# A change to a kernel

A Trainium2 kernel in raw Bass. Each change is traced through the code before it is run; then its result is given, and at the end why.

## The inputs

From the reference program:

~~~python
kernel_name = 'mk_gnn_ffn_d1_gnn_r8_d2da37'
~~~

The reference program's inputs, by name, type and shape:

~~~text
x: float32 [6250, 256]
src: int32 [200000]
dst: int32 [200000]
L0_gnn_W1: float32 [256, 256]
L0_gnn_b1: float32 [256]
L0_gnn_W2: float32 [256, 256]
L0_gnn_b2: float32 [256]
L0_gnn_W3: float32 [256, 256]
L0_gnn_b3: float32 [256]
L0_ffn_attention_mask: float32 [8, 1, 1, 512]
L0_ffn_wr: float32 [256, 1]
L0_ffn_br: float32 [1]
L0_ffn_w1: float32 [256, 1024]
L0_ffn_b1: float32 [1024]
L0_ffn_w2: float32 [1024, 256]
L0_ffn_b2: float32 [256]
~~~

## The kernel

This version passes the check below. Parts that the changes do not touch are left out, as marked.

~~~python
from contextlib import ExitStack
import numpy as np
import concourse.bass as bass
from concourse import mybir
ALU = mybir.AluOpType
ACT = mybir.ActivationFunctionType
AX = mybir.AxisListType
F32 = mybir.dt.float32
F16 = mybir.dt.float16
I32 = mybir.dt.int32
RED = bass.bass_isa.ReduceOp
P = 128
D = 256
HALVES = D // P
N = 6250
TILES = -(-N // P)
NP = TILES * P
LAST = N - (TILES - 1) * P
E = 200000
EJ = 13
ET = P * EJ
EFULL = E // (EJ * P)
EREST = E - EFULL * EJ * P
W = 16
HW = W // 2
WB = HW * TILES
WC = 2 * WB
WINDOWS = NP // W
WP = 98
WG = WINDOWS // WP
BLK = 448
BLOCKS = NP // BLK
PAIRS = BLOCKS // 2
BW = BLK // W
GW = P // W
HG = GW // 2
PT = 4
PAIR = 2
SETS = 2
GROUP_KEYS = P * TILES
KC = 7
CHUNKS = TILES // KC
PAD = 8191
HID = 4 * D
HM = HID // P
KEEP = max(1, int(0.5 * N)) - 1
# ... lines 47 to 52 stand in the diff
CHOICE_STEPS = 6 + 1 + 31 * 3 + 1
def build(nc, x, src, dst, gw, gb, wr, br, w1, b1, w2, b2, out):
    ctx = ExitStack()
    with ctx:
        def sb(name, shape, dt):
            return ctx.enter_context(nc.sbuf_tensor(name, shape, dt))
        def sem(name):
            return ctx.enter_context(nc.semaphore(name))
        adj = nc.dram_tensor("adj", (BLOCKS, P, TILES * BLK), F16, kind="Internal").ap()
        tile_ends = nc.dram_tensor("tile_ends", (2, ET), F32, kind="Internal").ap()
        dinv_dram = nc.dram_tensor("dinv_dram", (TILES, P), F32, kind="Internal").ap()
        turned_xn = nc.dram_tensor("turned_xn", (PAIRS, P, 2 * BLK * HALVES), F32, kind="Internal").ap()
        big_a = sb("big_a", [P, TILES * D], F32)
# ... lines 66 to 72 stand in the diff
        ident = sb("ident", [P, P], F32)
        ones = sb("ones", [P, P], F32)
        ones16 = sb("ones16", [P, P], F16)
        peaks = sb("peaks", [P, TILES], F32)
# ... lines 77 to 83 stand in the diff
                    big_b[:].rearrange("p (s d) -> p s d", s=TILES)]
        chunk = big_b[:].rearrange("p (c k d) -> p c k d", c=CHUNKS, k=KC)
        nodes = big_a[:].rearrange("p (t d) -> p t d", t=TILES)
        c_init = sem("c_init")
        with nc.Block() as block:
# ... lines 89 to 95 left out
            def _(dve):
                dve.memset(ones[:], 1.0)
                dve.memset(ones16[:], 1.0)
            @block.sync
            def _(sp):
                s = sem("s_weights")
                for l in range(3):
# ... lines 103 to 115 stand in the diff
        def sb(name, shape, dt):
            return ctx.enter_context(nc.sbuf_tensor(name, shape, dt))
        def ps(name, shape, dt):
            return ctx.enter_context(nc.psum_tensor(name, shape, dt))
        tmp = feat_all[:].rearrange("p t d -> p (t d)")
        dst_i = tmp[:, 0:ET].bitcast(I32)
        src_i = tmp[:, ET:2 * ET].bitcast(I32)
        dst_f = tmp[:, 2 * ET:3 * ET]
        key_r = tmp[:, 3 * ET:4 * ET]
        slo_r = tmp[:, 4 * ET:5 * ET]
        low_b = tmp[:, 5 * ET:6 * ET]
        high_b = tmp[:, 6 * ET:7 * ET]
        spare = lambda i: big_a[:, i * ET:(i + 1) * ET]
        scratch, iota_i, up, down = spare(0), spare(1).bitcast(I32), spare(2), spare(3)
        at = [0]
        def space(n):
            at[0] += n
            return row_space[:, at[0] - n:at[0]]
        key_t = space(ET)
        slo_t = space(ET)
        ohi = space(SETS * PT * WC // 2).bitcast(F16).rearrange("p (s n) -> p s n", s=SETS)
        olo = space(SETS * PT * P // 2).bitcast(F16).rearrange("p (s n) -> p s n", s=SETS)
        xs = space(PT7 * D).rearrange("p (t d) -> p t d", t=PT7)
        normed = space(D)
        turned = space(D)
        root_pair = sb("root_pair", [P, 2 * BLK], F32)
        moments = sb("moments", [P, 4], F32)
        junk = sb("junk", [P, D], F32)
        total, minus_mean, spread_of, rstd = (moments[:, i:i + 1] for i in range(4))
        eps_sb = sb("eps", [P, 1], F32)
        absw = spare(5)[:, 0:HALVES * D].rearrange("p (f d) -> p f d", f=HALVES)
        iota16 = sb("iota16", [P, WC], F16)
# ... lines 148 to 153 left out
        zeros16 = sb("zeros16", [P, BLK], F16)
        place = sb("place", [P, 2 * P - W], F16)
        spread = sb("spread", [P, 2, TILES + WB], F16)
        e_pad, e_rows, e_dve, e_pool, e_ends, e_rt, e_tr = (sem(n) for n in (
            "e_pad", "e_rows", "e_dve", "e_pool", "e_ends", "e_roundtrip", "e_transposed"))
        e_zero, e_colsum = sem("e_zero"), sem("e_colsum")
        e_bc, e_table, e_tload = sem("e_bc"), sem("e_table"), sem("e_tload")
        with ExitStack() as c2:
            tp = [c2.enter_context(nc.psum_tensor(f"tp{i}", [P, 4, P], F32)) for i in range(8)]
            with nc.Block() as block:
                @block.gpsimd
                def _(pool):
                    pool.iota(iota_i, pattern=[[1, ET]], base=0, channel_multiplier=0).then_inc(e_pool, 1)
                    pool.iota(thr_i[:, 0, :], pattern=[[W, WG]], base=0, channel_multiplier=W * WG).then_inc(e_pool, 1)
                    pool.iota(thr_i[:, 1, :], pattern=[[W, WG]], base=W, channel_multiplier=W * WG).then_inc(e_pool, 1)
# ... lines 169 to 171 left out
                    pool.memset(big_b[:].bitcast(F32), 0.0).then_inc(e_zero, 1)
                    pool.memset(xs, 0.0).then_inc(e_zero, 1)
# ... lines 174 to 177 left out
                    pool.affine_select(out=place[0:W], in_=place[0:W], compare_op=ALU.not_equal, fill=1.0,
                                       base=P - W, pattern=[[-1, 2 * P - W]], channel_multiplier=1).then_inc(e_pool, 1)
# ... lines 180 to 184 left out
                def _(sp):
# ... lines 186 to 195 left out
                    sp.dma_start(low_b, tile_ends[0:1, :].broadcast_to([P, ET])).then_inc(e_bc, 16)
                    sp.dma_start(high_b, tile_ends[1:2, :].broadcast_to([P, ET])).then_inc(e_bc, 16)
# ... lines 198 to 201 left out
                def _(dve):
# ... lines 203 to 220 left out
                    done(dve.scalar_tensor_tensor(key_r, dst_f, float(TILES), slo_r.bitcast(I32), ALU.mult, ALU.add))
# ... lines 222 to 230 left out
                    for g in range(WG):
                        done(dve.scalar_tensor_tensor(scratch[0:WP], high_b[0:WP], thr[:, 0, g:g + 1], down[0:WP],
                                                      ALU.is_ge, ALU.mult))
                        done(dve.tensor_reduce(found[:, 0, g:g + 1], scratch[0:WP], AX.X, ALU.max))
                        done(dve.scalar_tensor_tensor(scratch[0:WP], low_b[0:WP], thr[:, 1, g:g + 1], up[0:WP],
                                                      ALU.is_lt, ALU.mult))
                        done(dve.tensor_reduce(found[:, 1, g:g + 1], scratch[0:WP], AX.X, ALU.max))
                    done(dve.tensor_scalar(found[:, 0, :], found[:, 0, :], -1.0, float(ET), ALU.mult, ALU.add))
# ... lines 239 to 241 left out
                    done(dve.scalar_tensor_tensor(absw, gw_sb[:, 0], -1.0, gw_sb[:, 0], ALU.mult, ALU.max))
                    dve.wait_ge(e_colsum, 1)
                    done(dve.tensor_reduce(small[:, 1:2], tp[0][:, 0:2, :].rearrange("p k n -> p (k n)"), AX.X, ALU.max))
                    done(dve.tensor_scalar(small[:, 1:2], small[:, 1:2], 1.01 * D ** 0.5, None, ALU.mult))
                @block.tensor
                def _(pe):
# ... lines 248 to 258 left out
                    for f in range(HALVES):
                        mm = pe.matmul(tp[0][:, 0:2, :].rearrange("p k n -> p (k n)"), ones[:], absw[:, f], start=f == 0,
                                       stop=f == HALVES - 1)
                    mm.then_inc(e_colsum, 1)
        pw = [ps(f"pw{i}", [P, 2, 512], F32) for i in range(2)]
        pd, pc, px, ph = (ps(n, [P, 512], F32) for n in ("degrees", "roots_by_node", "turned_x", "product"))
        hot, used, win, evac, passed, deg, degout, free, based = (sem(n) for n in (
            "hot", "used", "win", "evac", "passed", "deg", "degout", "free", "based"))
        stored, x_in, x_tail, cols, cols_out = (sem(n) for n in (
            "stored", "x_tiles_in", "x_tail", "cols", "cols_out"))
        moment, l_root, l_cent, l_rec, l_n, l_t, l_o, l_mm, l_h = (sem(n) for n in (
            "moment", "l_root", "l_centred", "l_reciprocal", "l_normed", "l_turned", "l_stationary", "l_product", "l_h"))
        def in_table(e, t):
            return nc.s_assert_within(t, 0, ET - PT, skip_runtime_bounds_check_because=
                                      "ranges hold edge tiles up to the first of padding only, far from the table's end")
        def load_ranges(e, group):
            regs = [e.alloc_register(f"range{i}_{nc.next_id()}") for i in range(2 * GW)]
            e.reg_load(regs, ranges[0:1, bass.ds(group * 2 * GW, 2 * GW)])
            return regs
        with nc.Block() as block:
            @block.vector
            def _(dve):
                item = dve.alloc_register("item")
                dve.reg_mov(item, 0)
                last = [dve.alloc_register(f"last{i}") for i in range(SETS)]
                for register in last:
                    dve.reg_mov(register, 0)
                with dve.Fori(0, TILES) as group:
                    regs = load_ranges(dve, group)
                    dve.tensor_scalar(key_t, key_t, float(GROUP_KEYS), None, ALU.subtract).then_inc(based, 1)
                    dve.wait_ge(based, group + 1)
                    dve.sem_inc(passed, 1)
                    for u in range(GW):
                        with dve.Fori(regs[2 * u], regs[2 * u + 1], PT) as t:
                            t = in_table(dve, t)
                            for i in range(0, PT, PAIR):
                                n = dve.snap(dve.snap(last[u % SETS]) + (i + PAIR))
                                dve.wait_ge(used, n)
                                dve.tensor_tensor(olo[:, u % SETS, i * P:(i + PAIR) * P].rearrange("p (i n) -> p i n", i=PAIR),
                                                  iota16[:, 0:P].unsqueeze(1).broadcast_to([P, PAIR, P]),
                                                  slo_t[:, bass.ds(t + i, PAIR)].unsqueeze(2).broadcast_to([P, PAIR, P]),
                                                  ALU.is_equal)
                                for j in range(i, i + PAIR):
                                    dve.tensor_scalar(ohi[:, u % SETS, j * WC:(j + 1) * WC], iota16[:],
                                                      key_t[:, bass.ds(t + j, 1)], float(-u * WC),
                                                      ALU.subtract, ALU.is_equal).then_inc(hot, 1)
                            dve.reg_add(item, item, PT)
                            dve.reg_mov(last[u % SETS], item)
                    dve.wait_ge(l_root, group + 1)
                    dve.reciprocal(rstd, rstd).then_inc(l_rec, 1)
                    dve.wait_ge(hot, dve.snap(item))
                    dve.sem_inc(passed, 1)
            @block.tensor
            def _(pe):
                pe.sem_inc(used, PT)
                item = pe.alloc_register("pitem")
                pe.reg_mov(item, 0)
                def windows(group, regs, half):
                    for u in range(half * HG, half * HG + HG):
                        b = u % 2
                        own = pe.snap(group * -1 + TILES)
                        pe.wait_ge(evac, group * GW + u + 1)
# ... lines 321 to 341 left out
                def by_node():
# ... lines 343 to 345 left out
                    mm.then_inc(cols, 1)
                def turn(g):
                    pe.wait_ge(l_n, g + 1)
# ... lines 349 to 367 left out
                with pe.Fori(0, PAIRS) as pair:
                    with pe.Fori(0, KC // 2) as g:
                        group = pe.snap(pair * KC + g)
# ... lines 371 to 375 left out
                    group = pe.snap(pair * KC + KC // 2)
                    regs = load_ranges(pe, group)
                    windows(group, regs, 0)
                    degrees(1, KC - 1)
                    turn(group)
                    start_degrees(pe.snap(pair * 2))
                    by_node()
                    windows(group, regs, 1)
                    degrees(0, 0)
                    product(group)
                    with pe.Fori(0, KC // 2) as g:
                        group = pe.snap(pair * KC + KC // 2 + 1 + g)
                        regs = load_ranges(pe, group)
                        for half in range(2):
                            windows(group, regs, half)
                            degrees(0, g * 2 + 1 + half)
                            extra[half](group)
                    start_degrees(pe.snap(pair * 2 + 1))
                with pe.Fori(0, CHUNKS) as q:
# ... lines 395 to 400 left out
            def _(act):
                act.sem_inc(evac, 2)
                act.sem_inc(degout, 1)
                act.sem_inc(l_n, 1)
                act.preload_act_table(ACT.Sqrt)
                def out_windows(par, column, window, between):
                    for u in range(HG):
                        act.wait_ge(win, window + (u + 1))
                        act.activation(blocks16[par][:, :, bass.ds(column + u * W, W)]
# ... lines 410 to 413 left out
                def out_product(g):
                    act.wait_ge(l_mm, g + 1)
                    act.activation(feat_all[:, bass.ds(g, 1), :].rearrange("p o d -> p (o d)"), ph[:, 0:D],
                                   ACT.Copy).then_inc(l_h, 1)
                def put(g):
                    act.wait_ge(l_t, g + 1)
# ... lines 420 to 427 stand in the diff
                    act.activation(minus_mean, total, ACT.Copy, scale=-1.0 / D).then_inc(moment, 1)
                def squares_x(g, i):
                    act.wait_ge(moment, g * 3 + 2)
                    act.sem_inc(passed, 1)
                    act.activation(junk[:], tile_of_x(i), ACT.Square, bias=minus_mean,
# ... lines 433 to 435 left out
                    act.activation(rstd, spread_of, ACT.Sqrt, bias=eps_sb[:], scale=1.0 / D).then_inc(l_root, 1)
                def centre_x(i):
                    act.activation(normed, tile_of_x(i), ACT.Identity, bias=minus_mean).then_inc(l_cent, 1)
                def scale_x(g):
# ... lines 440 to 448 stand in the diff
                        lambda: put(group), lambda: root_x(group), lambda: centre_x(i), lambda: scale_x(group)))
                def out_degrees(b, half):
                    act.wait_ge(deg, b * CHUNKS + CHUNKS)
                    act.activation(root_pair[:, half * BLK:(half + 1) * BLK], pd[:, 0:BLK], ACT.Sqrt,
                                   scale=1.0 / ASCALE).then_inc(degout, 1)
                def out_by_node(pair):
                    act.wait_ge(cols, pair + 1)
                    act.activation(root_col[:, bass.ds(pair * PT7, PT7)], pc[:, 0:PT7], ACT.Copy).then_inc(cols_out, 1)
                def begin(b):
                    act.wait_ge(free, b + 1)
                    act.sem_inc(passed, 1)
                with act.Fori(0, PAIRS) as pair:
# ... lines 461 to 477 stand in the diff
                put(TILES)
                out_degrees(BLOCKS, 1)
                out_product(TILES + 1)
                out_by_node(PAIRS)
# ... lines 482 to 514 stand in the diff
            return ctx.enter_context(nc.sbuf_tensor(f"{name}{l}", shape, F32))
        def ps(name):
            return ctx.enter_context(nc.psum_tensor(f"{name}{l}", [P, 512], F32))
        ap = [[ps(f"agg{par}_{f}_") for f in range(HALVES)] for par in range(2)]
        hp = [ps(f"next{i}_") for i in range(2)]
        tmp = sb("tmp", [P, HALVES, BLK])
        fresh = sb("fresh", [P, HALVES, 2 * BLK])
        a_in = [sem(f"a_in{l}_{k}") for k in range(CHUNKS)]
        a_used, a_passed, a_scaled, a_out = (sem(f"{n}{l}") for n in ("a_used", "a_passed", "a_scaled", "a_out"))
        g_mm, g_h, g_peak = (sem(f"{n}{l}") for n in ("g_product", "g_h", "g_peak"))
        m_v, m_p, m_hi, m_lo = (sem(f"{n}{l}") for n in ("m_max", "m_all", "m_hi", "m_lo"))
        pmax, amax, scale, unscale = (small[:, i:i + 1] for i in range(4))
        expo = smalli[:, 0:1]
        h32 = feat.rearrange("p t d -> p (t d)")
        if l == 0:
            factor = sb("factor", [P, TILES])
            by_tile = ctx.enter_context(nc.sbuf_tensor("by_tile", [TILES, P], F32))
# ... lines 532 to 544 stand in the diff
            def _(sp):
                def fetch(b):
                    for k in range(CHUNKS):
                        if not isinstance(b, int) or b > 0:
                            sp.wait_ge(a_used, b * CHUNKS - CHUNKS + k + 1 if isinstance(b, int)
                                       else sp.snap(b * CHUNKS - CHUNKS + k + 1, min_val=1))
                            sp.sem_inc(a_passed, 1)
                        sp.dma_start(chunk[:, k].rearrange("p k d -> p (k d)"),
                                     adj[bass.ds(b, 1), :, k * KC * BLK:(k + 1) * KC * BLK]
                                     .rearrange("o p n -> (o p) n")).then_inc(a_in[k], 16)
                def store(p):
                    sp.wait_ge(n_o, p * PT7 + PT7 + 1)
                    sp.sem_inc(a_passed, 1)
                    sp.dma_start(turned_xn[bass.ds(p, 1)].rearrange("o p n -> (o p) n"),
                                 xt.rearrange("p f n -> p (f n)")).then_inc(n_st, 16)
                    sp.wait_ge(n_st, p * 16 + 16)
                    sp.sem_inc(x_free, 1)
                fetch(0)
                if l == 0:
                    sp.wait_ge(d_turned, 2)
                    sp.dma_start(dinv_dram, by_tile[:]).then_inc(d_row, 16)
                    sp.wait_ge(d_row, 16)
                    sp.dma_start(dinv_row, dinv_dram.rearrange("(o t) p -> o (t p)", o=1).broadcast_to([P, NP])).then_inc(d_row, 16)
                if not last:
                    with sp.Fori(1, BLOCKS) as b:
# ... lines 570 to 576 stand in the diff
                    sp.wait_ge(x_pad, 1)
                    sp.dma_start(feat[0:LAST, TILES - 1, :], x[full:N, :]).then_inc(x_in, 16)
                    fetch(1)
                    fetch(2)
                    with sp.Fori(1, PAIRS - 1) as p:
                        fetch(sp.snap(p * 2 + 1))
                        fetch(sp.snap(p * 2 + 2))
                        store(sp.snap(p - 1))
                    fetch(BLOCKS - 1)
                    store(PAIRS - 2)
                    store(PAIRS - 1)
            @block.tensor
            def _(pe):
                pe.sem_inc(g_mm, 1)
                if last:
                    pe.sem_inc(n_t, 1)
                def aggregate(b, par, first=False):
                    pe.wait_ge(a_scaled, b * HALVES + 2)
                    for k in range(TILES):
                        if k % KC == 0:
                            pe.wait_ge(a_in[k // KC], b * 16 + 16)
# ... lines 598 to 600 left out
                        for f in range(HALVES):
                            for q in range(2):
                                mm = pe.matmul(ap[par][f][:, 0:BLK], hh[:, q, k * D + f * P:k * D + (f + 1) * P],
                                               chunk[:, k // KC, k % KC, :], start=(k == 0 and q == 0),
                                               stop=(k == TILES - 1 and q == 1))
                        if k % KC == KC - 1:
                            mm.then_inc(a_used, 1)
                def onward(p):
                    pe.wait_ge(a_out, p * 2 * HALVES + 2 * HALVES + HALVES)
                    for i in range(PT7):
# ... lines 611 to 613 left out
                        for f in range(HALVES):
# ... lines 615 to 621 left out
                def turn_xn(p):
                    pe.wait_ge(own, p * OWN + 3 * PT7 + 2 + 1)
                    for i in range(PT7):
                        pe.wait_ge(n_o, p * PT7 + max(i - 1, 0) + 1)
                        for f in range(HALVES):
                            mm = pe.transpose(xp[i % 2][:, f * P:(f + 1) * P], xn[:, i, f * P:(f + 1) * P], ident[:])
                        mm.then_inc(n_t, 1)
# ... lines 629 to 651 left out
            def _(dve):
                dve.sem_inc(a_scaled, 2 * HALVES)
                dve.sem_inc(g_h, 1)
                dve.sem_inc(g_peak, 1)
# ... lines 656 to 658 left out
                if l == 0:
                    dve.sem_inc(m_v, 1)
# ... lines 661 to 669 left out
                dve.tensor_scalar(unscale, expo.bitcast(F32), 2.0 ** -13 / ASCALE, None, ALU.mult).then_inc(m_v, 1)
                dve.wait_ge(m_v, 5)
                if l == 0:
                    dve.tensor_scalar(factor[:], dinv_col, scale, None, ALU.mult).then_inc(m_v, 1)
# ... lines 674 to 688 left out
                if last:
                    dve.sem_inc(own, 1)
                    dve.wait_ge(m_lo, len(PIECES))
                    dve.memset(feat[:, TILES - 1, :], 0.0).then_inc(x_pad, 1)
                def scaled(b, par):
                    dve.wait_ge(a_used, b * CHUNKS + CHUNKS)
                    for f in range(HALVES):
                        dve.wait_ge(a_out, b * HALVES + f + 1)
                        dve.tensor_tensor(tmp[:, f], ap[par][f][:, 0:BLK], dinv_row[:, bass.ds(b * BLK, BLK)],
                                          ALU.mult).then_inc(a_scaled, 1)
                def next_h(p):
                    for i in range(PT7):
                        t = p * PT7 + i if isinstance(p, int) else dve.snap(p * PT7 + i)
                        dve.wait_ge(g_mm, t + 2)
                        dve.tensor_reduce(peaks[:, bass.ds(t, 1)], hp[i % 2][:, 0:D], AX.X, ALU.max,
                                          apply_absolute_value=True).then_inc(g_peak, 1)
                        dve.tensor_scalar(feat[:, bass.ds(t, 1), :].rearrange("p o d -> p (o d)"), hp[i % 2][:, 0:D],
                                          dinv_col[:, bass.ds(t, 1)], None, ALU.mult).then_inc(g_h, 1)
                def next_x(p):
                    base = 1
                    for i in range(PT7):
                        t = p * PT7 + i if isinstance(p, int) else dve.snap(p * PT7 + i)
                        tile = feat[:, bass.ds(t, 1), :].rearrange("p o d -> p (o d)")
# ... lines 712 to 714 left out
                    dve.sem_inc(a_passed, 1)
                    for i in range(PT7):
                        t = p * PT7 + i if isinstance(p, int) else dve.snap(p * PT7 + i)
                        dve.bn_stats(stats[:, i, :], feat[:, bass.ds(t, 1), :].rearrange("p o d -> p (o d)")).then_inc(own, 1)
                    dve.wait_ge(own, p * OWN + PT7 + base)
                    dve.sem_inc(a_passed, 1)
                    for i in range(PT7):
                        dve.bn_aggr(aggr[:, i, :], stats[:, i, :]).then_inc(own, 1)
                    dve.wait_ge(own, p * OWN + 2 * PT7 + base)
                    dve.tensor_scalar(rstd[:], aggr[:, :, 1], EPS, None, ALU.add).then_inc(own, 1)
                    dve.wait_ge(root, p + 1)
                    dve.reciprocal(rstd[:], rstd[:]).then_inc(own, 1)
                    dve.wait_ge(own, p * OWN + 2 * PT7 + 2 + base)
                    dve.wait_ge(n_t, p * PT7 + 1)
                    for i in range(PT7):
                        t = p * PT7 + i if isinstance(p, int) else dve.snap(p * PT7 + i)
                        dve.tensor_scalar(xn[:, i], feat[:, bass.ds(t, 1), :].rearrange("p o d -> p (o d)"),
                                          aggr[:, i, 0:1], rstd[:, i:i + 1], ALU.subtract, ALU.mult).then_inc(own, 1)
# ... lines 733 to 739 stand in the diff
                    dve.wait_ge(own, p * OWN + OWN + base)
                    dve.sem_inc(a_passed, 1)
                onward = next_x if last else next_h
# ... lines 743 to 749 stand in the diff
                    onward(p)
                scaled(BLOCKS - 1, 1)
                onward(PAIRS - 1)
            @block.scalar
            def _(act):
                act.preload_act_table(ACT.Identity)
                act.sem_inc(a_out, HALVES)
                if last:
                    act.sem_inc(n_o, 1)
# ... lines 759 to 762 left out
                if l == 0:
                    with act.Fori(0, PAIRS) as q:
                        for i in range(PT7):
                            t = act.snap(q * PT7 + i)
                            act.activation(hh[:, 0, bass.ds(t * D, D)], h32[:, bass.ds(t * D, D)], ACT.Copy,
                                           scale=factor[:, bass.ds(t, 1)]).then_inc(m_hi, 1)
# ... lines 769 to 772 left out
                def out_block(b, par, pairs_done):
                    act.wait_ge(g_mm, pairs_done * PT7 + 1)
                    for f in range(HALVES):
                        act.wait_ge(a_scaled, b * HALVES + f + 1 + 2 * HALVES)
                        act.activation(fresh[:, f, par * BLK:(par + 1) * BLK], tmp[:, f],
                                       ACT.Identity if last else ACT.Relu, bias=gb_sb[:, l, f:f + 1],
                                       scale=unscale).then_inc(a_out, 1)
                def root_of(p):
                    act.wait_ge(own, p * OWN + 2 * PT7 + 1 + 1)
                    act.activation(rstd[:], rstd[:], ACT.Sqrt).then_inc(root, 1)
                    act.preload_act_table(ACT.Identity)
                def xn_out(p):
                    act.wait_ge(x_free, p + 1)
                    for i in range(PT7):
                        act.wait_ge(n_t, p * PT7 + i + 2)
                        act.activation(xt[:, :, i * P:(i + 1) * P], xp[i % 2][:, 0:D].rearrange("p (f n) -> p f n", f=HALVES),
                                       ACT.Copy).then_inc(n_o, 1)
# ... lines 790 to 796 left out
                with act.Fori(start, PAIRS - 1) as p:
                    out_block(act.snap(p * 2 + 1), 1, p)
                    if last:
                        xn_out(act.snap(p - 1))
                    out_block(act.snap(p * 2 + 2), 0, p + 1)
                    if last:
                        root_of(p)
                out_block(BLOCKS - 1, 1, PAIRS - 1)
                if last:
                    xn_out(PAIRS - 2)
                    root_of(PAIRS - 1)
                    xn_out(PAIRS - 1)
            if l > 0:
                @block.gpsimd
# ... lines 811 to 817 stand in the diff
        free = big_b[:].bitcast(F32)
        w1_sb = sb("w1_sb", [P, HALVES, HID])
# ... lines 820 to 826 stand in the diff
        tri = sb("tri", [P, P])
        token = sb("token", [P, TILES], I32)
        part, greater, room = (small[:, i:i + 1] for i in (8, 9, 10))
        bound, tried, flip = (smalli[:, i:i + 1] for i in (1, 2, 3))
# ... lines 831 to 838 stand in the diff
            @block.gpsimd
            def _(pool):
                pool.iota(token[:], pattern=[[P, TILES]], base=0, channel_multiplier=1).then_inc(s_c, 1)
                pool.memset(tri[:], 1.0).then_inc(s_c, 1)
                pool.wait_ge(s_c, 2)
                pool.affine_select(out=tri[:], in_=tri[:], compare_op=ALU.is_gt, fill=0.0, base=0,
# ... lines 845 to 857 stand in the diff
                with sp.Fori(0, PAIRS - 1) as c:
                    sp.wait_ge(y_out, c * PT7 + PT7)
                    sp.sem_inc(o_passed, 1)
                    sp.dma_start(out[bass.ds(c * PT7 * P, PT7 * P), :].rearrange("(t p) d -> p t d", p=P),
                                 nodes[:, bass.ds(c * PT7, PT7), :]).then_inc(o_dma, 16)
                sp.wait_ge(y_out, TILES - 1)
                sp.dma_start(out[(TILES - PT7) * P:(TILES - 1) * P, :].rearrange("(t p) d -> p t d", p=P),
                             nodes[:, TILES - PT7:TILES - 1, :]).then_inc(o_dma, 16)
                sp.wait_ge(y_out, TILES)
                sp.dma_start(out[(TILES - 1) * P:N, :], nodes[0:LAST, TILES - 1, :]).then_inc(o_dma, 16)
                sp.wait_ge(o_dma, (PAIRS + 1) * 16)
            @block.vector
            def _(dve):
                n = [0]
                def done(ins):
                    n[0] += 1
# ... lines 874 to 880 stand in the diff
                done(dve.tensor_tensor(score[:], route[:], real[:], ALU.mult))
                done(dve.tensor_tensor(score[:], score[:], zeros[:], ALU.add))
                done(dve.memset(zeros[:], 0.0))
                for r in range(32):
                    if r == 0:
                        ins = dve.tensor_scalar(flags[:], score[:], 0.0, 0.0, ALU.is_ge, ALU.add, accum_out=part)
                    else:
                        done(dve.tensor_scalar(tried, bound, 1 << (31 - r), None, ALU.bitwise_xor))
                        ins = dve.tensor_scalar(flags[:], score[:], tried.bitcast(F32), 0.0, ALU.is_ge, ALU.add,
                                                accum_out=part)
                    ins.then_inc(s_part, 1)
                    dve.wait_ge(s_count, r + 1)
                    if r == 0:
                        done(dve.tensor_scalar(bound, count[:, 0:1], float(KEEP), -1.0, ALU.is_ge, ALU.add))
                    else:
                        done(dve.tensor_scalar(flip, count[:, 0:1], float(KEEP), float(1 << (31 - r)), ALU.is_ge, ALU.mult))
# ... lines 897 to 899 left out
                dve.tensor_scalar(chosen[:], score[:], edge, 0.0, ALU.is_gt, ALU.add, accum_out=part).then_inc(s_part, 1)
                dve.wait_ge(s_part, 33)
                dve.wait_ge(s_m, 1)
                done(dve.tensor_scalar(room, counts[:, 128:129], -1.0, float(KEEP), ALU.mult, ALU.add))
# ... lines 904 to 907 left out
                done(dve.scalar_tensor_tensor(tie[:], ahead[:], room, tie[:], ALU.is_lt, ALU.mult))
                done(dve.tensor_tensor(chosen[:], chosen[:], tie[:], ALU.add))
                done(dve.tensor_tensor(gate[:], chosen[:], route[:], ALU.mult))
                with dve.Fori(0, PAIRS) as c:
                    for i in range(PT7):
                        t = dve.snap(c * PT7 + i)
                        tile = nodes[:, bass.ds(t, 1), :].rearrange("p o d -> p (o d)")
                        dve.wait_ge(y_mm, t + 2)
                        dve.tensor_tensor(summed[:, i % 2], psz[4 + i % 2][:, 0:D], b2_b[:], ALU.add).then_inc(y_t, 1)
                        dve.wait_ge(y_t, t + 2)
                        dve.scalar_tensor_tensor(tile, summed[:, i % 2], gate[:, bass.ds(t, 1)], tile, ALU.mult,
# ... lines 919 to 921 left out
            def _(pe):
                pe.sem_inc(h_act, 4)
                pe.sem_inc(y_mm, 1)
                pe.sem_inc(y_t, 1)
                def total(r):
                    pe.wait_ge(s_part, r + 1)
                    pe.matmul(count[:, 0:1], ones[:], part, start=True, stop=True).then_inc(s_count, 1)
                def hidden(c, m, counting):
                    for g in range(2):
                        r = (2 * m + g) % 4
                        pe.wait_ge(h_act, c * 2 * HM + 2 * m + g + 1)
                        for k in range(HALVES):
                            mm = pe.matmul(psz[r][:, 0:BLK], w1_sb[:, k, m * P:(m + 1) * P],
                                           xt[:, bass.ds(c, 1), k, g * BLK:(g + 1) * BLK].rearrange("p o n -> p (o n)"),
                                           start=k == 0, stop=k == HALVES - 1)
                            if k == HALVES - 1:
# ... lines 938 to 940 left out
                def outputs(c):
                    pe.wait_ge(h_act, c * 2 * HM + 2 * HM + 4)
                    for i in range(PT7):
                        t = c * PT7 + i if isinstance(c, int) else pe.snap(c * PT7 + i)
                        pe.wait_ge(y_t, t + 1 if i == 0 else t)
                        for m in range(HM):
# ... lines 947 to 953 stand in the diff
                pe.wait_ge(s_part, 33)
                pe.wait_ge(s_v, CHOICE_STEPS)
                pe.matmul(counts[:, 0:TILES], tri[:], tie[:], start=True, stop=True)
# ... lines 957 to 962 stand in the diff
                    for m in range(HM):
                        hidden(c, m, False)
                    outputs(c)
# ... lines 966 to 972 stand in the diff
                            r = (2 * m + g) % 4
                            act.wait_ge(h_mm, c * 2 * HM + 2 * m + g + 1)
                            if m == 0 and g == 0:
                                act.wait_ge(y_mm, c * PT7 + 1)
                            act.activation(hid[:, m, g * BLK:(g + 1) * BLK], psz[r][:, 0:BLK], ACT.Gelu_apprx_tanh,
                                           bias=b1_sb[:, m:m + 1]).then_inc(h_act, 1)
# ... lines 979 to 994 left out
~~~

## The check

Each version is built for the chip and then run in the instruction-level simulator with its race detector on. The run must end, and the outputs must be finite and agree with the reference within bounds. A version can fail by a data race, a semaphore race, a deadlock, NaN or inf, wrong values, a read of memory that it has not written, or a refusal by the build. The simulator fills memory that was never written with NaN and refuses most reads of bytes that still belong to an earlier tile.

## Change 1, to the kernel above

~~~diff
--- before.py
+++ after.py
@@ -47,6 +47,7 @@
 ASCALE = 0.25
 EPS = 1e-5
 BN = 6
+EARLY = 4
 LAG = 2
 PT7 = 2 * BLK // P
 PIECES = (0, 1, 3, 7, 14, 21, 28, 35, 42)
@@ -66,7 +67,7 @@
         big_b = sb("big_b", [P, TILES * BLK], F16)
         feat_all = sb("feat", [P, LAG + TILES, D], F32)
         feat = feat_all[:, LAG:LAG + TILES, :]
-        row_space = sb("row_space", [P, max(2 * ET + SETS * PT * (WC + P) // 2 + (PT7 + 2) * D, NP + 2 * BLK * HALVES)], F32)
+        row_space = sb("row_space", [P, max(2 * ET + SETS * PT * (WC + P) // 2 + (PT7 + 2) * D, NP + 2 * BLK * HALVES + D)], F32)
         dinv_row = row_space[:, 0:NP]
         root_col = sb("root_col", [P, PT7 + TILES], F32)
         dinv_col = root_col[:, PT7:PT7 + TILES]
@@ -77,7 +78,9 @@
         route = sb("route", [P, TILES], F32)
         gw_sb = sb("gw_sb", [P, 3, HALVES, D], F32)
         gb_sb = sb("gb_sb", [P, 3, HALVES], F32)
-        small = sb("small", [P, 64], F32)
+        b2_b, b1_sb, br_b = sb("b2_b", [P, D], F32), sb("b1_sb", [P, HM], F32), sb("br_b", [P, 1], F32)
+        wr_b = sb("wr_b", [P, D], F32)
+        small = sb("small", [P, 16], F32)
         smalli = sb("smalli", [P, 8], I32)
         hh = big_a[:].bitcast(F16).rearrange("p (q n) -> p q n", q=2)
         blocks16 = [big_a[:].bitcast(F16)[:, 0:TILES * BLK].rearrange("p (s d) -> p s d", s=TILES),
@@ -103,13 +106,18 @@
                     sp.dma_start(gw_sb[:, l], gw[l].rearrange("(k p) n -> p k n", p=P)).then_inc(s, 16)
                     with nc.allow_non_contiguous_dma(reason="a bias of 256 values"):
                         sp.dma_start(gb_sb[:, l], gb[l].rearrange("(k p) -> p k", p=P)).then_inc(s, 16)
-                sp.wait_ge(s, 96)
+                with nc.allow_non_contiguous_dma(reason="small vectors"):
+                    sp.dma_start(b1_sb[:], b1.rearrange("(m p) -> p m", p=P)).then_inc(s, 16)
+                    sp.dma_start(wr_b[:], wr.rearrange("d o -> o d").broadcast_to([P, D])).then_inc(s, 16)
+                sp.dma_start(br_b[:], br.rearrange("(o d) -> o d", o=1).broadcast_to([P, 1])).then_inc(s, 16)
+                sp.dma_start(b2_b[:], b2.rearrange("(o d) -> o d", o=1).broadcast_to([P, D])).then_inc(s, 16)
+                sp.wait_ge(s, 160)
         build_adjacency(nc, sem, src, dst, x, adj, tile_ends, big_a, big_b, row_space, root_col, feat_all, ident,
                         ones, ones16, gw_sb, small, blocks16)
         for l in range(3):
             layer(nc, sem, l, adj, feat, hh, chunk, row_space, dinv_row, dinv_col, gw_sb, gb_sb, small, smalli, peaks, ident,
-                  dinv_dram, x, wr, route, turned_xn)
-        finish(nc, sem, feat, big_a, big_b, ones, small, smalli, route, turned_xn, br, w1, b1, w2, b2, out)
+                  dinv_dram, x, wr_b, route, turned_xn)
+        finish(nc, sem, feat, big_a, big_b, ones, small, smalli, route, turned_xn, br_b, w1, b1_sb, w2, b2_b, out)
 def build_adjacency(nc, sem, src, dst, x, adj, tile_ends, big_a, big_b, row_space, root_col, feat_all, ident,
                     ones, ones16, gw_sb, small, blocks16):
     with ExitStack() as ctx:
@@ -420,8 +428,8 @@
                     act.activation(turned, px[:, 0:D], ACT.Copy).then_inc(l_o, 1)
                 def tile_of_x(i):
                     return xs[:, bass.ds(i, 1), :].rearrange("p o d -> p (o d)")
-                def sum_x(g, pair, i):
-                    act.wait_ge(x_in, pair * 16 + 16)
+                def sum_x(g, pair, i, part):
+                    act.wait_ge(x_in, pair * 32 + (part * 16 + 16))
                     act.activation(junk[:], tile_of_x(i), ACT.Copy, accum_out=total).then_inc(moment, 1)
                 def mean_x(g):
                     act.wait_ge(moment, g * 3 + 1)
@@ -440,9 +448,9 @@
                     act.wait_ge(l_cent, g + 1)
                     act.wait_ge(l_rec, g + 1)
                     act.activation(normed, normed, ACT.Copy, scale=rstd).then_inc(l_n, 1)
-                def half0(par, column, group, pair, i):
+                def half0(par, column, group, pair, i, part):
                     out_windows(par, column, group * GW, (
-                        lambda: out_product(group), lambda: sum_x(group, pair, i), lambda: mean_x(group),
+                        lambda: out_product(group), lambda: sum_x(group, pair, i, part), lambda: mean_x(group),
                         lambda: squares_x(group, i)))
                 def half1(par, column, group, i):
                     out_windows(par, column, group * GW + HG, (
@@ -461,17 +469,17 @@
                     begin(act.snap(pair * 2))
                     with act.Fori(0, KC // 2) as g:
                         group = act.snap(pair * KC + g)
-                        half0(0, g * P, group, pair, g)
+                        half0(0, g * P, group, pair, g, 0)
                         half1(0, g * P + HG * W, group, g)
                     group = act.snap(pair * KC + KC // 2)
-                    half0(0, (KC // 2) * P, group, pair, KC // 2)
+                    half0(0, (KC // 2) * P, group, pair, KC // 2, 0)
                     out_degrees(act.snap(pair * 2), 1)
                     begin(act.snap(pair * 2 + 1))
                     half1(1, 0, group, KC // 2)
                     out_by_node(pair)
                     with act.Fori(0, KC // 2) as g:
                         group = act.snap(pair * KC + KC // 2 + 1 + g)
-                        half0(1, g * P + HG * W, group, pair, g + (KC // 2 + 1))
+                        half0(1, g * P + HG * W, group, pair, g + (KC // 2 + 1), 1)
                         half1(1, g * P + 2 * HG * W, group, g + (KC // 2 + 1))
                     out_degrees(act.snap(pair * 2 + 1), 0)
                 out_product(TILES)
@@ -482,33 +490,37 @@
             @block.sync
             def _(sp):
                 sp.sem_inc(free, 2)
-                def load_x(pair):
-                    sp.wait_ge(l_n, pair * PT7 + 1)
-                    sp.sem_inc(passed, 1)
-                    if isinstance(pair, int) and pair == PAIRS - 1:
+                def load_x(pair, part):
+                    i0, i1 = ((0, EARLY), (EARLY, PT7))[part]
+                    if not (isinstance(pair, int) and pair == 0):
+                        sp.wait_ge(l_n, (pair - 1) * PT7 + (i1 + 1))
+                        sp.sem_inc(passed, 1)
+                    if isinstance(pair, int) and pair == PAIRS - 1 and part == 1:
+                        i1 -= 1
                         sp.dma_start(xs[0:LAST, PT7 - 1, :], x[(TILES - 1) * P:N, :]).then_inc(x_tail, 16)
                         sp.wait_ge(x_tail, 16)
-                        sp.dma_start(xs[:, 0:PT7 - 1, :], x[(TILES - PT7) * P:(TILES - 1) * P, :]
-                                     .rearrange("(t p) d -> p t d", p=P)).then_inc(x_in, 16)
-                    else:
-                        sp.dma_start(xs, x[bass.ds(pair * PT7 * P, PT7 * P), :]
-                                     .rearrange("(t p) d -> p t d", p=P)).then_inc(x_in, 16)
+                    sp.dma_start(xs[:, i0:i1, :], x[bass.ds((pair * PT7 + i0) * P, (i1 - i0) * P), :]
+                                 .rearrange("(t p) d -> p t d", p=P)).then_inc(x_in, 16)
                 def store(b, par):
                     sp.wait_ge(evac, b * BW + (BW + 2))
                     sp.sem_inc(passed, 1)
                     sp.dma_start(adj[bass.ds(b, 1)].rearrange("o p n -> (o p) n"),
                                  blocks16[par].rearrange("p s d -> p (s d)")).then_inc(stored, 16)
-                def blocks_of(pair):
-                    load_x(pair)
+                def blocks_of(pair, following):
                     for par in range(2):
                         store(pair * 2 + par, par)
                         sp.wait_ge(stored, pair * 32 + (par * 16 + 16))
                         sp.sem_inc(free, 1)
-                with sp.Fori(0, PAIRS - 1) as pair:
-                    blocks_of(pair)
-                blocks_of(PAIRS - 1)
+                        if following is not None:
+                            load_x(following, par)
+                load_x(0, 0)
+                load_x(0, 1)
+                with sp.Fori(0, PAIRS - 2) as pair:
+                    blocks_of(pair, sp.snap(pair + 1))
+                blocks_of(PAIRS - 2, PAIRS - 1)
+                blocks_of(PAIRS - 1, None)
 def layer(nc, sem, l, adj, feat, hh, chunk, row_space, dinv_row, dinv_col, gw_sb, gb_sb, small, smalli, peaks, ident,
-          dinv_dram, x, wr, route, turned_xn):
+          dinv_dram, x, wr_b, route, turned_xn):
     last = l == 2
     with ExitStack() as ctx:
         def sb(name, shape):
@@ -532,13 +544,12 @@
             d_row, d_col, d_turned = sem("d_row"), sem("d_col"), sem("d_turned")
         if last:
             xp = [ps(f"turn{i}_") for i in range(2)]
-            wr_b = sb("wr_b", [P, D])
-            junk = sb("junk", [P, D])
+            junk = row_space[:, NP + 2 * BLK * HALVES:NP + 2 * BLK * HALVES + D]
             stats, aggr, rstd = sb("stats", [P, PT7, BN]), sb("aggr", [P, PT7, 2]), sb("rstd", [P, PT7])
             xn = sb("xn", [P, PT7, D])
             xt = row_space[:, NP:NP + HALVES * PT7 * P].rearrange("p (f n) -> p f n", f=HALVES)
-            x_in, x_pad, wr_in, own, root, n_t, n_o, n_st, x_free = (sem(n) for n in (
-                "x_in", "x_pad", "wr_in", "own", "root", "xn_turned", "xn_out", "xn_stored", "xt_free"))
+            x_in, x_pad, own, root, n_t, n_o, n_st, x_free = (sem(n) for n in (
+                "x_in", "x_pad", "own", "root", "xn_turned", "xn_out", "xn_stored", "xt_free"))
         OWN = 4 * PT7 + 3
         with nc.Block() as block:
             @block.sync
@@ -570,7 +581,6 @@
                         fetch(b)
                 else:
                     sp.sem_inc(x_free, 1)
-                    sp.dma_start(wr_b[:], wr.rearrange("d o -> o d").broadcast_to([P, D])).then_inc(wr_in, 16)
                     sp.wait_ge(m_lo, len(PIECES))
                     full = (TILES - 1) * P
                     sp.dma_start(feat[:, 0:TILES - 1, :], x[0:full, :].rearrange("(t p) d -> p t d", p=P)).then_inc(x_in, 16)
@@ -733,7 +743,7 @@
                     for i in range(PT7):
                         t = p * PT7 + i if isinstance(p, int) else dve.snap(p * PT7 + i)
                         dve.wait_ge(own, p * OWN + 3 * PT7 + 2 + i + base)
-                        dve.scalar_tensor_tensor(junk[:], xn[:, i], 1.0, wr_b[:], ALU.mult, ALU.mult,
+                        dve.scalar_tensor_tensor(junk, xn[:, i], 1.0, wr_b[:], ALU.mult, ALU.mult,
                                                  accum_out=route[:, bass.ds(t, 1)]).then_inc(own, 1)
                     seven = feat[:, bass.ds(p * PT7, PT7), :]
                     dve.tensor_tensor(seven, seven, xn[:], ALU.add).then_inc(own, 1)
@@ -743,7 +753,6 @@
                 scaled(0, 0)
                 if last:
                     dve.wait_ge(x_in, 32)
-                    dve.wait_ge(wr_in, 16)
                 with dve.Fori(0, PAIRS - 1) as p:
                     scaled(dve.snap(p * 2 + 1), 1)
                     scaled(dve.snap(p * 2 + 2), 0)
@@ -811,7 +820,7 @@
                 def _(pool):
                     pool.wait_ge(m_v, 1)
                     pool.partition_all_reduce(amax, pmax, P, RED.max).then_inc(m_p, 1)
-def finish(nc, sem, nodes, big_a, big_b, ones, small, smalli, route, turned_xn, br, w1, b1, w2, b2, out):
+def finish(nc, sem, nodes, big_a, big_b, ones, small, smalli, route, turned_xn, br_b, w1, b1_sb, w2, b2_b, out):
     with ExitStack() as ctx:
         def sb(name, shape, dt=F32):
             return ctx.enter_context(nc.sbuf_tensor(name, shape, dt))
@@ -820,7 +829,6 @@
         w2_sb = free[:, 0:HM * D].rearrange("p (m n) -> p m n", m=HM)
         hid = free[:, HM * D:HM * D + HM * PT7 * P].rearrange("p (m n) -> p m n", m=HM)
         xt = big_a[:].rearrange("p (c f n) -> p c f n", c=PAIRS, f=HALVES)
-        b2_b, b1_sb, br_b = sb("b2_b", [P, D]), sb("b1_sb", [P, HM]), sb("br_b", [P, 1])
         summed = sb("summed", [P, 2, D])
         score, tie, col, ahead, chosen, gate, real, zeros, flags = (sb(n, [P, TILES]) for n in (
             "score", "tie", "col", "ahead", "chosen", "gate", "real", "zeros", "flags"))
@@ -831,8 +839,8 @@
         psz = [ctx.enter_context(nc.psum_tensor(f"fp{i}", [P, 512], F32)) for i in range(8)]
         count = psz[6]
         counts = psz[7]
-        w_in, x_in, s_c, s_v, s_part, s_count, s_m = (sem(n) for n in (
-            "weights_in", "xt_in", "constants", "choice_step", "partial_count", "count_ready", "ties_ready"))
+        w1_in, w2_in, x_in, s_c, s_v, s_part, s_count, s_m = (sem(n) for n in (
+            "w1_in", "w2_in", "xt_in", "constants", "choice_step", "partial_count", "count_ready", "ties_ready"))
         h_mm, h_act, y_mm, y_out, o_dma, y_t, o_passed = (sem(n) for n in (
             "hidden_sum", "hidden_ready", "y_ready", "out_ready", "out_stored", "y_read", "o_passed"))
         with nc.Block() as block:
@@ -845,13 +853,9 @@
                                    pattern=[[1, P]], channel_multiplier=-1).then_inc(s_c, 1)
             @block.sync
             def _(sp):
-                sp.dma_start(w1_sb[:], w1.rearrange("(k p) n -> p k n", p=P)).then_inc(w_in, 16)
+                sp.dma_start(w1_sb[:], w1.rearrange("(k p) n -> p k n", p=P)).then_inc(w1_in, 16)
                 sp.dma_start(xt[:, 0].rearrange("p f n -> p (f n)"), turned_xn[0]).then_inc(x_in, 16)
-                with nc.allow_non_contiguous_dma(reason="small vectors"):
-                    sp.dma_start(b1_sb[:], b1.rearrange("(m p) -> p m", p=P)).then_inc(w_in, 16)
-                sp.dma_start(br_b[:], br.rearrange("(o d) -> o d", o=1).broadcast_to([P, 1])).then_inc(w_in, 16)
-                sp.dma_start(w2_sb, w2.rearrange("(m p) n -> p m n", p=P)).then_inc(w_in, 16)
-                sp.dma_start(b2_b[:], b2.rearrange("(o d) -> o d", o=1).broadcast_to([P, D])).then_inc(w_in, 16)
+                sp.dma_start(w2_sb, w2.rearrange("(m p) n -> p m n", p=P)).then_inc(w2_in, 16)
                 for c in range(1, PAIRS):
                     sp.wait_ge(x_in, 16 * c)
                     sp.dma_start(xt[:, c].rearrange("p f n -> p (f n)"), turned_xn[c]).then_inc(x_in, 16)
@@ -874,7 +878,6 @@
                     ins.then_inc(s_v, 1)
                     dve.wait_ge(s_v, n[0])
                 dve.wait_ge(s_c, 3)
-                dve.wait_ge(w_in, 80)
                 done(dve.tensor_scalar(route[:], route[:], br_b[:], None, ALU.add))
                 done(dve.tensor_scalar(real[:], token[:], float(N), None, ALU.is_lt))
                 done(dve.tensor_scalar(zeros[:], real[:], -1.0, 3.4e38, ALU.add, ALU.mult))
@@ -947,7 +950,7 @@
                             mm = pe.matmul(psz[4 + i % 2][:, 0:D], hid[:, m, i * P:(i + 1) * P], w2_sb[:, m, :],
                                            start=m == 0, stop=m == HM - 1)
                         mm.then_inc(y_mm, 1)
-                pe.wait_ge(w_in, 80)
+                pe.wait_ge(w1_in, 16)
                 pe.wait_ge(x_in, 16)
                 for m in range(HM):
                     hidden(0, m, True)
@@ -957,6 +960,7 @@
                 pe.matmul(counts[:, 128:129], ones[:], part, start=True, stop=True, skip_group_check=True)
                 pe.matmul(counts[:, 64:64 + TILES], ones[:], tie[:], start=True, stop=True,
                           skip_group_check=True).then_inc(s_m, 1)
+                pe.wait_ge(w2_in, 16)
                 outputs(0)
                 with pe.Fori(1, PAIRS) as c:
                     pe.wait_ge(x_in, c * 16 + 16)
@@ -966,7 +970,6 @@
             @block.scalar
             def _(act):
                 act.preload_act_table(ACT.Gelu_apprx_tanh)
-                act.wait_ge(w_in, 80)
                 with act.Fori(0, PAIRS) as c:
                     for m in range(HM):
                         for g in range(2):
~~~

### Trace

1. The diff, hunk by hunk.
 - `EARLY = 4` is new.
 - `row_space` gets `+ D` in its second `max` arm.
 - `b2_b`, `b1_sb`, `br_b`, `wr_b` become kernel-wide SBUF tensors; `small` shrinks from 64 to 16 columns.
 - The first block loads those four on `s_weights`; its wait goes from 96 to 160. Signatures follow.
 - `sum_x` and `half0` gain `part`; the wait on `x_in` becomes `pair * 32 + (part * 16 + 16)`.
 - `load_x` is split into tiles 0 to 3 and 4 to 6 of `xs`, and issued one pair ahead.
 - Layer 2: `junk` moves to `row_space`; the `wr_b` load, `wr_in` and its wait go.
 - `finish`: the small loads go; `w_in` splits into `w1_in` and `w2_in`; DVE and ACT lose `wait_ge(w_in, 80)`, and PE waits for each weight separately.

2. Constants: TILES = 49, NP = 6272, BLOCKS = 14, PAIRS = 7, PT7 = 7, KC = 7, BW = 28, WC = 784, ET = 1664. The first arm of `row_space` is 3328 + 8*912/2 + 9*256 = 9280 floats. The second becomes 6272 + 1792 + 256 = 8320. The allocation stays at 9280, and `junk` at 8064:8320 lies inside it. `dinv_row` ends at 6272 and `xt` at 8064, so neither overlaps `junk`.

3. Does SBUF still fit in layer 2? Printed persistent tensors: big_a 50176, big_b 43904, feat 52224, row_space 37120, root_col 224, ident 512, ones 512, ones16 256, peaks 196, route 196, gw_sb 6144, gb_sb 24, b2_b 1024, b1_sb 32, br_b 4, wr_b 1024, small 64, smalli 32: 193668 bytes. Layer 2 adds tmp 3584, fresh 7168, stats 168, aggr 56, rstd 28, xn 7168: 18172. The sum is 211840 against about 212992 usable. Before the change the same sum had 192 more in `small`, 2048 for layer-local `wr_b` and `junk`, and 2084 less persistent: 211996. The peak shrinks by 156 bytes. During the adjacency build, the printed tensors add about 9.3 KB plus small tables, below that peak. Space closes as far as printed lines go.

4. Who writes the four small vectors before their first read? SP in the first block issues 6 loads before and 4 more, and `sp.wait_ge(s, 160)` needs all 10*16 increments. Only the full sum is waited on, so completion order does not matter. The block ends before later blocks begin, which covers the removed `wr_in` and the `br_b`, `b1_sb`, `b2_b` waits. Shapes agree: `b1_sb` [128, 8], `wr_b` [128, 256].

5. `small` at 16 columns: printed uses are 0 to 3 and 8 to 10. These stay in range.

6. `finish`: `w1_in` has one DMA and a wait of 16; `w2_in` likewise, ahead of `outputs(0)`. Later `outputs(c)` follow on the same engine. ACT's `hid` work waits for `h_mm`, which comes after PE's wait on `w1_in`. `x_in` there is serialized by `sp.wait_ge(x_in, 16 * c)` before each next load. This closes.

7. Are `xs` tiles overwritten early? `l_n` starts at 1, and group g raises it to g + 2 after `centre_x` and `scale_x`. `load_x(pair, 0)` waits for (pair-1)*7 + 5, so groups 0 to 3 of the earlier pair are finished. Part 1 waits for (pair-1)*7 + 8, so group 6 is finished. For pair 1 these are 5 and 8; for pair 6, 40 and 43. `xs` is read by sum, squares and centre; `l_cent` is waited for before the scale. No overwrite is found.

8. Loop ends: `Fori(0, 5)` gives pairs 0 to 4 with following 1 to 5; then `blocks_of(5, 6)` and `blocks_of(6, None)`. Pair 6 part 1 waits with i1 = 7, then loads tiles 4 and 5 plus the 106-row tail. The tail is waited on through `x_tail` before the `x_in` load is issued. Each pair gives 32 to `x_in`, so the totals match.

9. Could SP deadlock? After storing block 2*pair, SP blocks on `l_n` for group 3. ACT needs `free >= 2*pair + 2` for `begin(2*pair + 1)`, which the initial 2 plus 2*pair increments already give. Group 6 likewise needs no later SP action: part 1 of its data was issued before this pair's stores. After block 2*pair+1, part 1 waits for group 6, which can finish. No cycle appears.

10. Can `x_in` be met by the wrong DMA? SP runs `load_x(0, 0)` and `load_x(0, 1)` with no wait between, as `if not (isinstance(pair, int) and pair == 0)` skips the `l_n` wait. Each ends in `.then_inc(x_in, 16)`. ACT then waits for 0*32 + 16 = 16 and reads `xs` tile 0. The Trainium skill's DMA page says a DMA's 16 increments come from engines finishing independently, that completion is not FIFO per issuing engine, and that two DMAs in flight sharing one semaphore can satisfy a wait meant for the first. Here some of part 1's increments can bring `x_in` to 16 while part of tiles 0 to 3 is outstanding.

11. Does anything else order the two? The only reader of `x_in` shown is `sum_x`, on ACT. No line between the loads waits for 16, and issuing both from SP does not order completion. So the wait at 16 can be met by different increments. The suspicion stands.

12. Later pairs: part 0 of pair 1 waits for `l_n >= 5`, then part 1 waits for a store and `l_n >= 8`. All of those concern pair 0's groups. None is a wait on `x_in` itself, but here the waited store stands between the two loads, unlike at pair 0. The old code issued one `x_in` load per pair, with the next held behind `l_n` that followed ACT's wait on it; at pair 0 the order is lost only now.

13. Weighing: space, lifetimes, `l_n` counts, `junk` and weight waits close. The `x_in` sharing stays open on every schedule at pair 0, as the two loads are unordered by construction. The consequent read of `xs` before its data is a secondary effect; the first thing to meet is the wait at 16 that two DMAs' increments can satisfy. The forecast is a semaphore race on `x_in`.

Verdict before the run: it fails with a semaphore race (chance of passing: 8 in 100).

### Result

The version failed with a semaphore race.

~~~text
SemaphoreRace: Activation (I-9415) waits for semaphore $124 x_tiles_in >= 16, which can be met by SP (I-2788) (incremented it to 16) and also by SP (I-2789) (incremented it to 32): on hardware the wait may pass after either.
~~~

## Trying a fix

Steps 10 and 11 found it: SP's I-2788 and I-2789 are the two pair-0 loads behind `x_tiles_in` >= 16. Each part needs its own semaphore, counting 16 per pair; a wait between the loads would undo the early issue.

~~~diff
--- before.py
+++ after.py
@@ -273,6 +273,7 @@
         hot, used, win, evac, passed, deg, degout, free, based = (sem(n) for n in (
             "hot", "used", "win", "evac", "passed", "deg", "degout", "free", "based"))
-        stored, x_in, x_tail, cols, cols_out = (sem(n) for n in (
-            "stored", "x_tiles_in", "x_tail", "cols", "cols_out"))
+        stored, x_tail, cols, cols_out = (sem(n) for n in (
+            "stored", "x_tail", "cols", "cols_out"))
+        x_in = [sem(f"x_tiles_in{part}") for part in range(2)]
         moment, l_root, l_cent, l_rec, l_n, l_t, l_o, l_mm, l_h = (sem(n) for n in (
             "moment", "l_root", "l_centred", "l_reciprocal", "l_normed", "l_turned", "l_stationary", "l_product", "l_h"))
@@ -430,5 +431,5 @@
                     return xs[:, bass.ds(i, 1), :].rearrange("p o d -> p (o d)")
                 def sum_x(g, pair, i, part):
-                    act.wait_ge(x_in, pair * 32 + (part * 16 + 16))
+                    act.wait_ge(x_in[part], pair * 16 + 16)
                     act.activation(junk[:], tile_of_x(i), ACT.Copy, accum_out=total).then_inc(moment, 1)
                 def mean_x(g):
@@ -501,5 +502,5 @@
                         sp.wait_ge(x_tail, 16)
                     sp.dma_start(xs[:, i0:i1, :], x[bass.ds((pair * PT7 + i0) * P, (i1 - i0) * P), :]
-                                 .rearrange("(t p) d -> p t d", p=P)).then_inc(x_in, 16)
+                                 .rearrange("(t p) d -> p t d", p=P)).then_inc(x_in[part], 16)
                 def store(b, par):
                     sp.wait_ge(evac, b * BW + (BW + 2))
~~~

Each semaphore now gets one load per pair. The next load on it waits for `l_n` from group 3 or 6 of the earlier pair, which follows ACT's waits on that semaphore, so no later increment can stand in. Pair 6 still gives 16 to each. The cost is one more semaphore. What remains is a left-out line that uses `x_in`, or a fault in the layer or `finish` parts that the race hid; both look unlikely. Chance of passing: 88 in 100.

The patched version passed the check.

The run confirms the cause and the cure: each half now has its own count, and both halves may still be in flight together, so no overlap is given up. The patched version was not run on a chip. One clause goes too far: "a wait between the loads would undo the early issue". Such a wait would order part 1 after part 0 has landed, yet later pairs' loads would still go out one pair ahead.

## Why change 1 failed

The rule for DMA increments like these is that one a wait did not count is safe only when it is ordered after the wait, or after the increments that the wait counted. By the Trainium skill's DMA page, issue order on one engine gives neither. Before the change there was one `x_in` load per pair, each held behind `l_n`.

The result could go wrong on a chip too: ACT could sum tile 0 of `xs` before it has wholly landed. The failing version was not run on a chip.

The trace in hindsight. The forecast of failure was right. Step 10 decided it, with step 11 ruling out any ordering line. Step 3 rests on the printed tensors only, since parts are left out, and step 5 on the printed uses of `small`. The patched version keeps the space, weight-wait and tile-reuse changes and passes, so those doubts are settled as far as the check goes. No second fault showed.

To carry over. When one DMA is split into two that may be in flight together, check whether they still share a semaphore: a wait for the first half's count can be met by the second half's increments, even when one engine issues both in order.
